# A change to a kernel

A Trainium2 kernel in raw Bass. Each change is traced through the code before it is run; then its result is given, and at the end why.

## The inputs

From the reference program:

~~~python
kernel_name = 'mk_xattn_ffn_d4_seqx_r4_9b000d'
~~~

The reference program's inputs, by name, type and shape:

~~~text
x: float32 [4, 512, 256]
ctx_1024: float32 [4, 512, 256]
fside_BxSxS2_0: float32 [4, 512, 512]
mask_1x1xSxS2_ik0: int32 [1, 1, 512, 512]
mask_1x1xSxS2_ic1: int32 [1, 1, 512, 512]
L0_xattn_wq: float32 [256, 256]
L0_xattn_bq: float32 [256]
L0_xattn_wk: float32 [256, 256]
L0_xattn_bk: float32 [256]
L0_xattn_wv: float32 [256, 256]
L0_xattn_bv: float32 [256]
L0_xattn_wo: float32 [256, 256]
L0_xattn_bo: float32 [256]
L0_ffn_gate_w: float32 [16, 256]
L0_ffn_w1: float32 [16, 256, 1024]
L0_ffn_w2: float32 [16, 1024, 256]
L1_xattn_w_q: float32 [256, 1024]
L1_xattn_b_q: float32 [1024]
L1_xattn_w_k: float32 [256, 1024]
L1_xattn_b_k: float32 [1024]
L1_xattn_w_v: float32 [256, 1024]
L1_xattn_b_v: float32 [1024]
L1_xattn_w_o: float32 [1024, 256]
L1_xattn_b_o: float32 [256]
L1_xattn_ln_g: float32 [256]
L1_xattn_ln_b: float32 [256]
L1_ffn_gate_w: float32 [32, 256]
L1_ffn_gate_b: float32 [32]
L1_ffn_w1: float32 [32, 257, 1024]
L1_ffn_w2: float32 [32, 1025, 256]
L2_xattn_Wq: float32 [256, 256]
L2_xattn_Wkv: float32 [512, 256]
L2_xattn_Wo: float32 [256, 256]
L2_ffn_gate_w: float32 [256, 8]
L2_ffn_bias: float32 [8]
L2_ffn_up_w: float32 [8, 256, 1024]
L2_ffn_up_b: float32 [8, 1024]
L2_ffn_down_w: float32 [8, 1024, 256]
L2_ffn_down_b: float32 [8, 256]
L2_ffn_sw_up: float32 [256, 1024]
L2_ffn_sb_up: float32 [1024]
L2_ffn_sw_down: float32 [1024, 256]
L2_ffn_sb_down: float32 [256]
L3_xattn_Wk: float32 [256, 256]
L3_xattn_bk: float32 [256]
L3_xattn_Wv: float32 [256, 256]
L3_xattn_bv: float32 [256]
L3_xattn_Wo: float32 [256, 256]
L3_xattn_bo: float32 [256]
L3_xattn_gammas: float32 [16, 1, 1]
L3_ffn_U1: float32 [256, 64]
L3_ffn_V1: float32 [64, 1024]
L3_ffn_b1: float32 [1024]
L3_ffn_U2: float32 [1024, 64]
L3_ffn_V2: float32 [64, 256]
L3_ffn_b2: float32 [256]
~~~

## The kernel

This version passes the check below. Parts that the changes do not touch are left out, as marked.

~~~python
from contextlib import ExitStack
import numpy as np
import concourse.bass as bass
from concourse import mybir
F32 = mybir.dt.float32
BF16 = mybir.dt.bfloat16
I32 = mybir.dt.int32
U32 = mybir.dt.uint32
ALU = mybir.AluOpType
ACT = mybir.ActivationFunctionType
AX = mybir.AxisListType
ds = bass.ds
P = 128
B, S, D = 4, 512, 256
N = B * S
NT = N // P
TB = S // P
KD = D // P
H = 16
# ... lines 20 to 23 left out
        self.nc, self.dram, self.ctx = nc, dram, ctx
# ... lines 25 to 33 left out
    def sb(self, ctx, name, shape, dt):
        return ctx.enter_context(self.nc.sbuf_tensor(name, shape, dt))
    def ps(self, ctx, name, shape, dt):
        return ctx.enter_context(self.nc.psum_tensor(name, shape, dt))
    def sem(self, name):
        self.layer_sems.append(self.nc.alloc_semaphore(name=name))
        return self.layer_sems[-1]
# ... lines 41 to 48 left out
            def _(pool):
                for first, end in zip(starts, ends):
                    pool.sem_clear(range(first, end))
# ... lines 52 to 57 left out
    nc, dram = c.nc, c.dram
# ... lines 59 to 61 left out
        def _(sp):
            x = dram["x"].rearrange("(t p) d -> p t d", p=P)
            for n in range(B):
                sp.dma_start(c.x[:, n * TB:(n + 1) * TB, :], x[:, n * TB:(n + 1) * TB, :]).then_inc(x_loaded[n], 16)
            sp.dma_start(c.ident[:], dram["ident"]).then_inc(c.resident_loaded, 16)
            sp.dma_start(c.ctxT[:], dram["ctxT"].rearrange("(k p) t -> p k t", p=P)).then_inc(c.resident_loaded, 16)
# ... lines 68 to 80 left out
def layer_norm(c, owner, tag, loads=None, prepare=None):
    nc = c.nc
    c.xn = c.sb(owner, tag + "x_normed", [P, NT, D], F32)
    c.xnT = c.sb(owner, tag + "x_normed_T", [P, KD, N], F32)
# ... lines 85 to 97 left out
                def _(sp):
                    loads(sp)
# ... lines 100 to 140 left out
def project_split(c, ctx, tag, jobs, weights_loaded, n_loads, dest, rope=None):
    nc = c.nc
    NJ = len(jobs)
    R = 4
# ... lines 145 to 227 left out
            def _(pool):
                with pool.Fori(0, B) as b:
                    for j in range(NJ):
                        n = b * NJ + (j + 1)
                        pool.wait_ge(mid_done, n)
                        nc.gpsimd.tensor_tensor(parts[:, j % R, 2, :], rest[:, j % R, :], parts[:, j % R, 1, :],
                                                ALU.subtract).then_inc(lo_done, 1)
# ... lines 235 to 269 left out
                def _(act):
                    beside[0](act)
                @block.gpsimd
                def _(pool):
                    beside[1](pool)
# ... lines 275 to 291 left out
def wait_pos(eng, sem, value):
    if not isinstance(value, int) or value > 0:
        eng.wait_ge(sem, value)
# ... lines 295 to 317 left out
    LOADS = 16 * (len(QB) + len(KB))
# ... lines 319 to 324 left out
        pT = c.sb(ctx, tag + "probs_T", [P, 2, TB, S], F32)
# ... lines 326 to 344 left out
        s2_done, p_done = c.sem(tag + "s2_done"), c.sem(tag + "p_done")
        o_done, o_read, rden_done = (c.sem(tag + n) for n in ("o_done", "o_read", "rden_done"))
# ... lines 347 to 583 left out
def grouped(eng, body):
    U = B * H
# ... lines 586 to 592 left out
def attention16(c, tag, qs, ks, vaug, o_dram, mask=None):
    nc = c.nc
    dk, HD, U, RING, G = 16, 16 * H, B * H, 8, 4
    VW, PW = dk + 1, 32
    NG = U // G
    QB, KB = [0, 0, 1, 1, 0, 2], [0, 1, 0, 1, 2, 0]
    ROWS = 6 * dk
    LOADS = 16 * (len(QB) + len(KB))
# ... lines 601 to 605 left out
        pT = c.sb(ctx, tag + "probs_T", [P, RING, TB, S], F32)
# ... lines 607 to 618 left out
        s2_done, p_done = c.sem(tag + "s2_done"), c.sem(tag + "p_done")
        o_done, o_read, rden_done = (c.sem(tag + n) for n in ("o_done", "o_read", "rden_done"))
# ... lines 621 to 833 left out
def output_projection(c, tag, HD, o_dram, wo, bo, loads, weights_loaded, n_loads, ln=None, eps=1e-6):
# ... lines 835 to 842 left out
        turned, copied, summed, added = (c.sem(tag + n) for n in ("o_turned", "o_copied", "o_summed", "o_added"))
# ... lines 844 to 856 left out
            def _(sp):
                for t in range(NT):
                    wait_pos(sp, turned, t - 3)
                    sp.dma_start(o[:, t % 4, :], o_dram[t * P:(t + 1) * P, :]).then_inc(o_loaded[t % 4], 16)
                    if t == 1:
                        loads(sp)
# ... lines 863 to 935 left out
def attention_layer(c, tag, dk, names, scale, mask=None, rope=False, ln=None):
    nc, dram = c.nc, c.dram
    HD = H * dk
# ... lines 939 to 944 left out
        loaded = c.sem(tag + "w_loaded")
# ... lines 946 to 1013 left out
    nc, dram = c.nc, c.dram
# ... lines 1015 to 1020 left out
        def loads(sp):
            sp.dma_start(wo[:], dram[wo_n].rearrange("(k p) n -> p k n", p=P)).then_inc(out_loaded, 16)
            if bo_n:
                sp.dma_start(bo[:], dram[bo_n].partition_broadcast(P)).then_inc(out_loaded, 16)
            if ln:
                for t, name in zip(lnp, ln):
                    sp.dma_start(t[:], dram[name].partition_broadcast(P)).then_inc(out_loaded, 16)
        output_projection(c, tag, HD, o_dram, wo, bo[:] if bo_n else None, loads, out_loaded, n, lnp)
def prepare_all_masked(c, tag, vw, vaug, mask_set):
    nc = c.nc
    mq, mT, am, vsum = mask_set
    W = H * vw
# ... lines 1033 to 1039 left out
            def _(dve):
                nc.vector.memset(onesf[:], 1.0).then_inc(ones_set, 1)
                nc.vector.tensor_reduce(count[:], mq[:], AX.X, ALU.max).then_inc(counted, 1)
                dve.wait_ge(counted, 1)
                nc.vector.tensor_scalar(am[:], count[:], 0.0, None, ALU.is_lt)
                dve.wait_ge(done, 1)
                nc.vector.tensor_copy(vsum[:].rearrange("p (b w) -> p b w", b=B), vs[:, :, 0:W])
# ... lines 1047 to 1071 left out
def expert_weights(c, ctx, tag, NW=3, FT=8):
# ... lines 1073 to 1077 left out
def expert_blocks(c, tag, blocks, NB, disp, eout, w1, w2, gelu, biases=None, expert_of=None, ring=None, ahead=0):
    nc = c.nc
    FT = 8
# ... lines 1081 to 1084 left out
    NW, M = 3, 6
    with ExitStack() as ctx:
# ... lines 1087 to 1089 left out
        hT = c.sb(ctx, tag + "hiddenT", [P, 2, FT, NB], F32)
# ... lines 1091 to 1099 left out
        turned, copied, h_done, g_done, o_done, o_copied = (
            c.sem(tag + n) for n in ("e_turned", "e_copied", "h_done", "g_done", "eo_done", "eo_copied"))
# ... lines 1102 to 1108 left out
        def there(u):
            return not isinstance(u, int) or 0 <= u < blocks
        with nc.Block() as block:
# ... lines 1112 to 1206 left out
            def _(act):
                def body(u, i):
# ... lines 1209 to 1213 left out
                    for j in range(FT // 2):
                        act.wait_ge(h_done, u * (FT // 2) + (j + 1))
                        if biases:
                            for f in (2 * j, 2 * j + 1):
                                nc.scalar.activation(hT[:, i % 2, f, :], hp[:, j, f % 2, 0:NB], gelu,
                                                     bias=b1s[:, i % NW, f:f + 1]).then_inc(g_done, 1)
# ... lines 1220 to 1276 left out
def top1_experts(c):
    nc, dram = c.nc, c.dram
    tag = "L0f_"
    E, CAP = 16, 160
# ... lines 1281 to 1284 left out
    with ExitStack() as ctx:
# ... lines 1286 to 1289 left out
        with ExitStack() as lctx:
# ... lines 1291 to 1301 left out
            lg, onehot, ex, pre_a, pre_b = big
# ... lines 1303 to 1311 left out
            loaded, zeroed, cleared, lg_done, chain, exp_asked, exp_done, asked, rdone, put_ready = (
                c.sem(tag + n) for n in ("loaded", "zeroed", "cleared", "lg_done", "chain", "exp_asked",
                                               "exp_done", "ranks_asked", "ranks_done", "put_ready"))
# ... lines 1315 to 1356 left out
                def _(act):
                    act.wait_ge(exp_asked, 1)
                    nc.scalar.activation(ex[:], ex[:], ACT.Exp).then_inc(exp_done, 1)
# ... lines 1360 to 1406 left out
                def _(pool):
                    for t in range(NT):
                        nc.gpsimd.indirect_dma_start(
                            got[:, t, :], None, eout, bass.IndirectOffsetOnAxis(slot_get[:, t:t + 1], 0)
                        ).then_inc(fetched[t], 16)
                @block.vector
                def _(dve):
                    for t in range(NT):
                        dve.wait_ge(fetched[t], 16)
                        nc.vector.scalar_tensor_tensor(c.x[:, t, :], got[:, t, :], weight[:, t:t + 1], c.x[:, t, :],
                                                       ALU.mult, ALU.add).then_inc(renewed, 1)
                        tile_stats(c, dve, renewed, t)
def expert_choice(c):
    nc, dram = c.nc, c.dram
    tag = "L1f_"
    E, F, FT = 32, 1024, 8
    G, J, W = E // 4, 4, 32
    N1, N2 = 8, 4
    with ExitStack() as ctx:
# ... lines 1426 to 1439 left out
        with ExitStack() as lctx:
            gate = c.sb(lctx, tag + "gate", [P, KD, E], F32)
            gate_b = c.sb(lctx, tag + "gate_b", [P, 1], F32)
            loaded = c.sem(tag + "loaded")
# ... lines 1444 to 1454 left out
            lg, ex, rest = (c.sb(lctx, tag + n, [P, S], F32) for n in ("lg", "ex", "rest"))
# ... lines 1456 to 1466 left out
                def _(pool):
                    nc.gpsimd.memset(mu[:], 0.0).then_inc(mu_cleared, 1)
# ... lines 1469 to 1491 left out
                def _(act):
                    act.wait_ge(nm_done, 1)
                    nc.scalar.activation(ex[:], lg[:], ACT.Exp, bias=nm[:], accum_out=den[:]).then_inc(ex_done, 1)
# ... lines 1495 to 1514 left out
        with ExitStack() as ectx:
            h = c.sb(ectx, tag + "h", [P, 2, F], F32)
            hb = c.sb(ectx, tag + "hT_biased", [P, 2, J, FT, B], F32)
            hT = c.sb(ectx, tag + "hT", [P, 2, J, FT, W], F32)
            b2 = c.sb(ectx, tag + "b2", [P, G, D], F32)
            stage = c.sb(ectx, tag + "stage", [P, G, D], F32)
            o = c.sb(ectx, tag + "o_by_batch", [P, B, D], F32)
            hps = c.ps(ectx, tag + "hps", [P, 2, F], F32)
            tps = c.ps(ectx, tag + "htps", [P, FT, P], F32)
            ops = c.ps(ectx, tag + "ops", [P, 2, 512], F32)
            b2_loaded, o_cleared, hT_cleared = (c.sem(tag + n) for n in ("b2_loaded", "o_cleared", "hT_cleared"))
            h_done, h_left, h_right, hT_done, b_done, g_done, o_done, o_staged, o_moved, summed, added = (
                c.sem(tag + n) for n in ("h_done", "h_left", "h_right", "hT_done", "b_done", "g_done", "o_done",
                                         "o_staged", "o_moved", "summed", "added"))
            HF = F // 2
            with nc.Block() as block:
# ... lines 1531 to 1550 left out
                def _(pool):
                    nc.gpsimd.memset(hT[:], 0.0).then_inc(hT_cleared, 1)
                    nc.gpsimd.memset(o[:], 0.0).then_inc(o_cleared, 1)
# ... lines 1554 to 1619 left out
                def _(dve):
                    dve.wait_ge(b1_loaded, 16)
                    dve.wait_ge(b2_loaded, 16)
                    for g in range(G):
# ... lines 1624 to 1628 left out
                        if g >= 2:
                            dve.wait_ge(g_done, g - 1)
# ... lines 1631 to 1634 left out
                        one.then_inc(b_done, 1)
                        dve.wait_ge(o_done, g + 1)
                        nc.vector.tensor_tensor(stage[:, g, :], ops[:, g % 2, 0:D], b2[:, g, :], ALU.add
                                                ).then_inc(o_staged, 1)
                    for t in range(NT):
                        dve.wait_ge(summed, t + 1)
                        nc.vector.tensor_tensor(c.x[:, t, :], c.x[:, t, :], ops[:, t % 2, 0:D], ALU.add
                                                ).then_inc(added, 1)
                        tile_stats(c, dve, added, t)
def low_rank_ffn(c):
# ... lines 1645 to 1739 stand in the diff
    E, F, FT, BLK = 8, 1024, 8, 128
    NBLK = (2 * N + E * (BLK - 1)) // BLK
# ... lines 1742 to 1747 left out
    with ExitStack() as ctx:
# ... lines 1749 to 1754 left out
        bias = c.sb(ctx, tag + "bias", [P, E], F32)
# ... lines 1756 to 1758 left out
        loaded = c.sem(tag + "loaded")
        def loads(sp):
            sp.dma_start(gate[:], dram["L2_gate"].rearrange("(k p) e -> p k e", p=P)).then_inc(loaded, 16)
            sp.dma_start(bias[:], dram["L2_bias"].partition_broadcast(P)).then_inc(loaded, 16)
            sp.dma_start(tri[:], dram["tri"]).then_inc(loaded, 16)
            sp.dma_start(iota[:], dram["iota16"]).then_inc(loaded, 16)
            sp.dma_start(starts[:], dram["block_starts"][:, 0:NBLK]).then_inc(loaded, 16)
            shared.loads(sp)
        layer_norm(c, ctx, tag, loads)
        with ExitStack() as rctx:
# ... lines 1769 to 1785 left out
            hps = c.ps(rctx, tag + "shps", [P, 4, 512], F32)
            ops = c.ps(rctx, tag + "sops", [P, 2, 512], F32)
            zeroed, cleared, lgT_done, lgT_copied, lg_done, chain, sg_asked, sg_done, asked, rdone, put_ready = (
# ... lines 1789 to 1793 left out
                def _(sp):
                    sp.wait_ge(zeroed, 1)
                    for r in range(0, SL, ZR * P):
                        sp.dma_start(disp[r:r + ZR * P, :].rearrange("(p r) d -> p (r d)", p=P), zero[:]
                                     ).then_inc(cleared, 16)
# ... lines 1799 to 1836 left out
                def _(act):
                    act.wait_ge(sg_asked, 1)
                    nc.scalar.activation(lg[:], lg[:], ACT.Sigmoid).then_inc(sg_done, 1)
                    act.wait_ge(shared.loaded, 64)
                    for b in range(3):
                        shared.gelu(act, hps, b)
# ... lines 1843 to 1908 left out
        with ExitStack() as gctx:
# ... lines 1910 to 1912 left out
            hps = c.ps(gctx, tag + "late_shps", [P, 4, 512], F32)
            ops = c.ps(gctx, tag + "late_sops", [P, 2, 512], F32)
            fetched = [c.software_sem(f"{tag}fetched{n}") for n in range(4)]
            added, summed, bigs, plus, recips, renewed = (
                c.sem(tag + n) for n in ("added", "y_first", "y_bigs", "y_plus", "y_recips", "x_renewed"))
            with nc.Block() as block:
                @block.gpsimd
                def _(pool):
                    for t in range(NT):
                        wait_pos(pool, added, t - 3)
                        for j in range(2):
                            nc.gpsimd.indirect_dma_start(
                                got[j][:, t % 4, :], None, eout, bass.IndirectOffsetOnAxis(slots[j][:, t:t + 1], 0)
                            ).then_inc(fetched[t % 4], 16)
                @block.tensor
                def _(pe):
                    shared.down(pe, ops, 2)
                    shared.up(pe, hps, 3, range(FT))
                    shared.down(pe, ops, 3)
                @block.scalar
                def _(act):
                    shared.gelu(act, hps, 3)
# ... lines 1935 to 1970 left out
class SharedExpert:
# ... lines 1972 to 1975 left out
        self.b1 = c.sb(ctx, tag + "sb1", [P, 8], F32)
        self.b2 = c.sb(ctx, tag + "sb2", [P, D], F32)
        self.b2s = c.sb(ctx, tag + "sb2s", [P, D], F32)
        self.hT = c.sb(ctx, tag + "shT", [P, 2, 8, S], F32)
        self.loaded = c.sem(tag + "s_loaded")
        self.h_done, self.g_done, self.o_done, self.added, self.scaled = (
            c.sem(tag + n) for n in ("s_h_done", "s_g_done", "s_o_done", "s_added", "s_scaled"))
    def loads(self, sp):
        dram = self.c.dram
        sp.dma_start(self.w1[:], dram["L2_sw1"].rearrange("(k p) r -> p k r", p=P)).then_inc(self.loaded, 16)
        sp.dma_start(self.w2[:], dram["L2_sw2"].rearrange("(f p) r -> p f r", p=P)).then_inc(self.loaded, 16)
        sp.dma_start(self.b1[:], dram["L2_sb1"]).then_inc(self.loaded, 16)
        sp.dma_start(self.b2[:], dram["L2_sb2"].partition_broadcast(P)).then_inc(self.loaded, 16)
# ... lines 1989 to 2020 left out
def distance_weights(c, ctx, tag, apart, gamma):
    nc, dram = c.nc, c.dram
    distance = c.sb(ctx, tag + "distance", [P, TB, S], F32)
    gam, neg, low, e, pos = (c.sb(ctx, f"{tag}gamma{n}", [P, H], F32) for n in range(5))
    loaded = [c.sem(f"{tag}pd_loaded{b}") for b in range(B)]
    cl, sig_done, exp_done, chain, e_asked, e_done, l_asked, l_done = (
# ... lines 2027 to 2030 left out
    def loads(sp):
        for b in range(B):
            sp.dma_start(batch(b), dram["pdiff"][b * S:(b + 1) * S, :].rearrange("(t p) k -> p t k", p=P)
                         ).then_inc(loaded[b], 16)
        sp.dma_start(distance[:], dram["distance"].rearrange("(t p) k -> p t k", p=P)).then_inc(cl, 16)
        sp.dma_start(gam[:], dram["gammas"].partition_broadcast(P)).then_inc(cl, 16)
# ... lines 2037 to 2052 left out
    def vector(dve):
# ... lines 2054 to 2058 left out
        dve.wait_ge(e_done, 1)
# ... lines 2060 to 2070 left out
def distance_attention(c, tag, qs, ks, vaug, o_dram, mask, apart, gamma):
    nc = c.nc
    dk = 16
    HD = H * dk
# ... lines 2075 to 2080 stand in the diff
    LOADS = 12 * 16
    mq, am, vsum, row_mask = mask
    with ExitStack() as ctx:
        qst = c.sb(ctx, tag + "q_stack", [P, RING, S], BF16)
        kst = c.sb(ctx, tag + "k_stack", [P, RING, S], BF16)
        nm1 = c.sb(ctx, tag + "nm1", [P, F], F32)
        rl, mx2, nm2 = (c.sb(ctx, tag + n, [P, F], F32) for n in ("rl", "mx2", "nm2"))
# ... lines 2088 to 2094 stand in the diff
        vsu = c.sb(ctx, tag + "v_sum_pair", [P, 2, 2, VW], F32)
        pick = c.sb(ctx, tag + "pick", [P, 2, VW], F32)
        oT = c.sb(ctx, tag + "o_turned", [P, S], F32)
        amr = c.sb(ctx, tag + "all_masked_row", [P, TB, P], F32)
        rdm = c.sb(ctx, tag + "rdm", [P, TB, 2], F32)
        osb = c.sb(ctx, tag + "o_batch", [P, 2 * TB, HD], F32)
        sA = c.ps(ctx, tag + "scores", [P, TB, 512], F32)
# ... lines 2102 to 2115 stand in the diff
        def run(eng, body):
            for k in range(-2, 8):
# ... lines 2118 to 2123 left out
        def there(u):
            return not isinstance(u, int) or 0 <= u < U
        with nc.Block() as block:
            @block.sync
            def _(sp):
                def load_group(g):
                    b, hg, half = g // 4, g % 4, g % 2
                    if g >= 2:
                        sp.wait_ge(b_done, 16 * (g - 1))
# ... lines 2133 to 2219 left out
            def _(pool):
                def values(u, i, g):
                    wait_pos(pool, o_done, g + (-1))
                    b, h, q = u // H, u % H, i % 4 // 2
                    nc.gpsimd.tensor_copy(vsu[:, q, i % 2, :], vsum[:, ds(u * VW, VW)])
# ... lines 2225 to 2239 stand in the diff
                                            ALU.min)
                    nc.gpsimd.tensor_scalar(nm2[:, f:f + 2], mx2[:, f:f + 2], -1.0, -MASKED_L3 * 1e-6, ALU.mult,
                                            ALU.min).then_inc(mhi_done, 1)
                    pool.wait_ge(mhi_done, u * 2 + (half + 1))
# ... lines 2244 to 2255 stand in the diff
                        if there(k + 1):
                            distance(k + 1, (i + 1) % 8, half)
                        if there(k + (-2)):
                            max_parts(k + (-2), (i - 2) % 8, half)
                pool.wait_ge(cleared, 1)
                run(pool, body)
            @block.scalar
            def _(act):
                def first_exp(u, i, t):
                    f = (i % 4) * TB + t
                    act.wait_ge(m_done, u * TB + (t + 1))
# ... lines 2267 to 2288 stand in the diff
                        wait_pos(act, w_done, g + (-1))
                    nc.scalar.activation(pT[:, i % 4, :, t * P:(t + 1) * P], tp[:], ACT.Exp).then_inc(p_done, 1)
                def turned_copy(g):
                    act.wait_ge(w_done, g + 1)
                    wait_pos(act, o_done, g)
                    nc.scalar.copy(oT[:], op[:]).then_inc(oT_copied, 1)
                def body(k, i, g):
                    for t in range(TB):
                        u, iu, tt = tile_at(k, i, t, 6)
                        if there(u):
                            first_exp(u, iu, tt)
                        u, iu, tt = tile_at(k, i, t, -12)
                        if there(u):
                            last_exp(u, iu, tt, g + (-1 if i % 2 else -2))
# ... lines 2303 to 2312 stand in the diff
                act.wait_ge(cleared, 1)
                run(act, body)
            @block.vector
            def _(dve):
                nc.vector.memset(amr[:], 0.0)
                nc.vector.memset(vst[:], 0.0)
# ... lines 2319 to 2326 stand in the diff
                def maxima(u, i, t):
                    f = (i % 4) * TB + t
                    dve.wait_ge(a_done, u * TB + (t + 1))
                    nc.vector.tensor_reduce(nm1[:, f:f + 1], sA[:, t, :], AX.X, ALU.max, negate=True
                                            ).then_inc(m_done, 1)
                def behind(u, i, t):
                    f = (i % 4) * TB + t
                    dve.wait_ge(e_done, u * TB + (t + 1))
                    wait_pos(dve, t_done, u * TB + (t + 1 - F))
                    nc.vector.tensor_tensor_scan(fz[:, f, :], ex[:, t, :], sA[:, t, 0:1].to_broadcast([P, S + 1]), 0.0,
                                                 ALU.add, ALU.bypass).then_inc(f_done, 1)
                def share(u, i, half):
                    f = (i % 4) * TB + 2 * half
                    dve.wait_ge(f_done, u * TB + (2 * half + 2))
                    nc.vector.reciprocal(rl[:, f:f + 2], fz[:, f:f + 2, S]).then_inc(rl_done, 1)
# ... lines 2342 to 2359 stand in the diff
                    dve.wait_ge(rd_done, g * 2 + 1)
                    nc.vector.tensor_tensor(rdm[:], rdm[:], row_mask[:].unsqueeze(2).to_broadcast([P, TB, 2]), ALU.mult
# ... lines 2362 to 2365 left out
                    to = osb[:, ds((b % 2) * TB, TB), ds(h * dk, 2 * dk)].rearrange("p t (h d) -> p t h d", h=2)
                    one = nc.vector.tensor_tensor(to, o4[:, :, :, 0:dk],
                                                  rdm[:].unsqueeze(3).to_broadcast([P, TB, 2, dk]), ALU.mult)
# ... lines 2369 to 2376 stand in the diff
                        if t == 3 and i % 2 and there(k + (-4)):
                            outputs(g + (-2))
                        u, iu, tt = tile_at(k, i, t, -8)
                        if there(u):
                            faded(u, iu, tt)
                        u, iu, tt = tile_at(k, i, t, 4)
                        if there(u) and t % 2:
# ... lines 2384 to 2388 left out
def distance_layer(c):
    nc, dram = c.nc, c.dram
# ... lines 2391 to 2395 left out
    with ExitStack() as ctx:
# ... lines 2397 to 2402 left out
        gamma = c.sb(ctx, tag + "neg_gamma", [P, H], F32)
        loaded = c.sem(tag + "w_loaded")
        with ExitStack() as wctx:
# ... lines 2406 to 2413 left out
            def loads(sp):
# ... lines 2415 to 2440 left out
            def _(sp):
                sp.dma_start(out.rearrange("(t p) d -> p t d", p=P), c.x[:]).then_inc(stored, 16)
                sp.wait_ge(stored, 16)
# ... lines 2444 to 2476 left out
def host_layout(i):
# ... lines 2478 to 2515 left out
    last = np.zeros((4, 32, 8, D), np.float32)
# ... lines 2517 to 2529 left out
    d["mask1"] = a(i["mask_1x1xSxS2_ic1"].reshape(S, S)[:, ::-1])
# ... lines 2531 to 2537 stand in the diff
    d["L3_U1"], d["L3_V1"], d["L3_b1"] = i["L3_ffn_U1"], i["L3_ffn_V1"], cols(i["L3_ffn_b1"])
    d["L3_U2"], d["L3_V2"], d["L3_b2"] = i["L3_ffn_U2"], i["L3_ffn_V2"], i["L3_ffn_b2"]
# ... lines 2540 to 2547 left out
    arrays, dram = {}, {}
    for name, v in host_layout(inputs).items():
        arrays[f"in_{name}"] = v
        dram[name] = nc.dram_tensor(f"in_{name}", v.shape, mybir.dt.from_np(v.dtype), kind="ExternalInput").ap()
# ... lines 2552 to 2555 left out
~~~

## The check

Each version is built for the chip and then run in the instruction-level simulator with its race detector on. The run must end, and the outputs must be finite and agree with the reference within bounds. A version can fail by a data race, a semaphore race, a deadlock, NaN or inf, wrong values, a read of memory that it has not written, or a refusal by the build. The simulator fills memory that was never written with NaN and refuses most reads of bytes that still belong to an earlier tile.

## Change 1, to the kernel above

~~~diff
--- before.py
+++ after.py
@@ -1645,95 +1645,112 @@
     nc, dram = c.nc, c.dram
     tag = "L3f_"
     F, FT, R = 1024, 8, 64
+    G = B // 2
     with ExitStack() as ctx:
-        layer_norm(c, ctx, tag)
         u1 = c.sb(ctx, tag + "u1", [P, KD, R], F32)
-        v1 = c.sb(ctx, tag + "v1", [R, F], F32)
+        v1 = c.sb(ctx, tag + "v1", [P, F], F32)
         b1 = c.sb(ctx, tag + "b1", [P, FT], F32)
         u2 = c.sb(ctx, tag + "u2", [P, FT, R], F32)
-        v2 = c.sb(ctx, tag + "v2", [R, D], F32)
+        v2 = c.sb(ctx, tag + "v2", [P, D], F32)
         b2 = c.sb(ctx, tag + "b2", [P, D], F32)
-        pT = c.sb(ctx, tag + "pT", [R, 2, S], F32)
-        hT = c.sb(ctx, tag + "hT", [P, FT, S], F32)
-        qT = c.sb(ctx, tag + "qT", [R, 2, S], F32)
+        loaded = c.sem(tag + "loaded")
+        def loads(sp):
+            sp.dma_start(u1[:], dram["L3_U1"].rearrange("(k p) r -> p k r", p=P)).then_inc(loaded, 16)
+            sp.dma_start(b1[:], dram["L3_b1"]).then_inc(loaded, 16)
+            sp.dma_start(u2[:], dram["L3_U2"].rearrange("(f p) r -> p f r", p=P)).then_inc(loaded, 16)
+            for h in range(2):
+                sp.dma_start(v1[h * R:(h + 1) * R, :], dram["L3_V1"]).then_inc(loaded, 16)
+                sp.dma_start(v2[h * R:(h + 1) * R, :], dram["L3_V2"]).then_inc(loaded, 16)
+            sp.dma_start(b2[:], dram["L3_b2"].partition_broadcast(P)).then_inc(loaded, 16)
+        LOADS = 16 * 8
+        layer_norm(c, ctx, tag, loads)
+        pT = c.sb(ctx, tag + "pT", [P, G, S], F32)
+        hT = c.sb(ctx, tag + "hT", [P, 4, 2, S], F32)
+        qT = c.sb(ctx, tag + "qT", [P, G, S], F32)
         pps = c.ps(ctx, tag + "pps", [P, 512], F32)
-        hps = c.ps(ctx, tag + "hps", [P, 4, 512], F32)
+        hps = c.ps(ctx, tag + "hps", [P, 2, 2, 512], F32)
         qps = c.ps(ctx, tag + "qps", [P, 512], F32)
         ops = c.ps(ctx, tag + "ops", [P, 2, 512], F32)
-        loaded, p_done, p_copied, h_done, g_done, q_done, q_copied, o_done, added = (
-            c.sem(tag + n) for n in ("loaded", "p_done", "p_copied", "h_done", "g_done", "q_done", "q_copied",
-                                          "o_done", "added"))
+        p_done, p_copied, h_done, g_done, q_done, q_copied, o_done, added = (
+            c.sem(tag + n) for n in ("p_done", "p_copied", "h_done", "g_done", "q_done", "q_copied", "o_done", "added"))
         biased = c.sem(tag + "x_biased")
         with nc.Block() as block:
-            @block.sync
-            def _(sp):
-                sp.dma_start(u1[:], dram["L3_U1"].rearrange("(k p) r -> p k r", p=P)).then_inc(loaded, 16)
-                sp.dma_start(v1[:], dram["L3_V1"]).then_inc(loaded, 16)
-                sp.dma_start(b1[:], dram["L3_b1"]).then_inc(loaded, 16)
-                sp.dma_start(u2[:], dram["L3_U2"].rearrange("(f p) r -> p f r", p=P)).then_inc(loaded, 16)
-                sp.dma_start(v2[:], dram["L3_V2"]).then_inc(loaded, 16)
-                sp.dma_start(b2[:], dram["L3_b2"].partition_broadcast(P)).then_inc(loaded, 16)
             @block.tensor
             def _(pe):
-                def low_rank(b):
+                def low_rank(g):
+                    wait_pos(pe, p_copied, g)
                     for k in range(KD):
-                        last = nc.tensor.matmul(pps[0:R, :], u1[:, k, :], c.xnT[:, k, b * S:(b + 1) * S],
-                                                start=(k == 0), stop=(k == KD - 1))
+                        for h in range(2):
+                            b = 2 * g + h
+                            last = nc.tensor.matmul(pps[h * R:(h + 1) * R, :], u1[:, k, :],
+                                                    c.xnT[:, k, b * S:(b + 1) * S], start=(k == 0), stop=(k == KD - 1))
                     last.then_inc(p_done, 1)
-                pe.wait_ge(loaded, 96)
-                low_rank(0)
-                for b in range(B):
-                    pe.wait_ge(p_copied, b + 1)
-                    for f in range(FT):
-                        n = b * FT + f
-                        wait_pos(pe, g_done, n - 3)
-                        nc.tensor.matmul(hps[:, n % 4, :], v1[:, f * P:(f + 1) * P], pT[:, b % 2, :], start=True,
-                                         stop=True).then_inc(h_done, 1)
-                        if f >= 2:
-                            pe.wait_ge(g_done, n - 1)
-                            nc.tensor.matmul(qps[0:R, :], u2[:, f - 2, :], hT[:, f - 2, :], start=(f == 2), stop=False)
-                    for f in (FT - 2, FT - 1):
-                        pe.wait_ge(g_done, b * FT + f + 1)
-                        last = nc.tensor.matmul(qps[0:R, :], u2[:, f, :], hT[:, f, :], start=False,
-                                                stop=(f == FT - 1))
-                    last.then_inc(q_done, 1)
-                    if b + 1 < B:
-                        low_rank(b + 1)
-                    pe.wait_ge(q_copied, b + 1)
-                    for t in range(TB):
-                        n = b * TB + t
-                        wait_pos(pe, added, n - 1)
-                        nc.tensor.matmul(ops[:, n % 2, 0:D], qT[:, b % 2, t * P:(t + 1) * P], v2[:], start=True,
-                                         stop=True).then_inc(o_done, 1)
+                def widen(g, f):
+                    n = g * FT + f
+                    wait_pos(pe, g_done, n - 1)
+                    for h in range(2):
+                        last = nc.tensor.matmul(hps[:, n % 2, h, :], v1[h * R:(h + 1) * R, f * P:(f + 1) * P],
+                                                pT[h * R:(h + 1) * R, g, :], start=True, stop=True)
+                    last.then_inc(h_done, 1)
+                def narrow(g, f):
+                    n = g * FT + f
+                    pe.wait_ge(g_done, n + 1)
+                    if f == 0:
+                        wait_pos(pe, q_copied, g)
+                    for h in range(2):
+                        last = nc.tensor.matmul(qps[h * R:(h + 1) * R, :], u2[:, f, :], hT[:, n % 4, h, :],
+                                                start=(f == 0), stop=(f == FT - 1))
+                    if f == FT - 1:
+                        last.then_inc(q_done, 1)
+                def back(g, t):
+                    pe.wait_ge(q_copied, g + 1)
+                    wait_pos(pe, added, 2 * (g * TB + t))
+                    for h in range(2):
+                        last = nc.tensor.matmul(ops[:, h, 0:D], qT[h * R:(h + 1) * R, g, t * P:(t + 1) * P],
+                                                v2[h * R:(h + 1) * R, :], start=True, stop=True)
+                    last.then_inc(o_done, 1)
+                pe.wait_ge(loaded, LOADS)
+                for g in range(G):
+                    low_rank(g)
+                pe.wait_ge(p_copied, 1)
+                for n in range(G * FT + 2):
+                    g, f = n // FT, n % FT
+                    if n < G * FT:
+                        if g and f == 0:
+                            pe.wait_ge(p_copied, g + 1)
+                        widen(g, f)
+                    if n >= 2:
+                        narrow((n - 2) // FT, (n - 2) % FT)
+                    if g and 4 <= f < 4 + TB and n < G * FT:
+                        back(g - 1, f - 4)
+                for t in range(TB):
+                    back(G - 1, t)
             @block.scalar
             def _(act):
-                act.wait_ge(loaded, 96)
-                for b in range(B):
-                    wait_pos(act, q_done, b)
-                    for f in range(FT):
-                        n = b * FT + f
-                        act.wait_ge(h_done, n + 1)
-                        nc.scalar.activation(hT[:, f, :], hps[:, n % 4, :], ACT.Gelu_apprx_tanh, bias=b1[:, f:f + 1]
-                                             ).then_inc(g_done, 1)
+                act.wait_ge(loaded, LOADS)
+                for n in range(G * FT):
+                    g, f = n // FT, n % FT
+                    act.wait_ge(h_done, n + 1)
+                    nc.scalar.activation(hT[:, n % 4, :, :], hps[:, n % 2, :, :], ACT.Gelu_apprx_tanh,
+                                         bias=b1[:, f:f + 1]).then_inc(g_done, 1)
             @block.vector
             def _(dve):
-                dve.wait_ge(loaded, 96)
+                dve.wait_ge(loaded, LOADS)
+                for g in range(G):
+                    dve.wait_ge(p_done, g + 1)
+                    nc.vector.tensor_copy(pT[:, g, :], pps[:]).then_inc(p_copied, 1)
                 nc.vector.tensor_tensor(c.x[:], c.x[:], b2[:].unsqueeze(1).to_broadcast([P, NT, D]), ALU.add
                                         ).then_inc(biased, 1)
                 dve.wait_ge(biased, 1)
-                dve.wait_ge(p_done, 1)
-                nc.vector.tensor_copy(pT[:, 0, :], pps[0:R, :]).then_inc(p_copied, 1)
-                for b in range(B):
-                    dve.wait_ge(q_done, b + 1)
-                    nc.vector.tensor_copy(qT[:, b % 2, :], qps[0:R, :]).then_inc(q_copied, 1)
-                    if b + 1 < B:
-                        dve.wait_ge(p_done, b + 2)
-                        nc.vector.tensor_copy(pT[:, (b + 1) % 2, :], pps[0:R, :]).then_inc(p_copied, 1)
+                for g in range(G):
+                    dve.wait_ge(q_done, g + 1)
+                    nc.vector.tensor_copy(qT[:, g, :], qps[:]).then_inc(q_copied, 1)
                     for t in range(TB):
-                        n = b * TB + t
-                        dve.wait_ge(o_done, n + 1)
-                        nc.vector.tensor_tensor(c.x[:, n, :], c.x[:, n, :], ops[:, n % 2, 0:D], ALU.add
-                                                ).then_inc(added, 1)
+                        dve.wait_ge(o_done, g * TB + t + 1)
+                        for h in range(2):
+                            n = (2 * g + h) * TB + t
+                            nc.vector.tensor_tensor(c.x[:, n, :], c.x[:, n, :], ops[:, h, 0:D], ALU.add
+                                                    ).then_inc(added, 1)
 def top2_experts(c):
     nc, dram = c.nc, c.dram
     tag = "L2f_"
@@ -2075,6 +2092,7 @@
     VW, PW = dk + 1, 32
     U = B * H
     RING = 8
+    FLOOR = 11.512925464970229
     F = 16
     QPART, KPART = [0, 0, 1, 1, 0, 2], [0, 1, 0, 1, 2, 0]
     ROWS = 6 * dk
@@ -2088,7 +2106,9 @@
         nmp = c.sb(ctx, tag + "neg_max_parts", [P, F, 2], BF16)
         ex = c.sb(ctx, tag + "first_exp", [P, TB, S + 1], F32)
         fz = c.sb(ctx, tag + "fade", [P, F, S + 1], F32)
-        tiny = c.sb(ctx, tag + "tiny", [P, 1], F32)
+        power = c.sb(ctx, tag + "power", [P, 2], F32)
+        floor = c.sb(ctx, tag + "floor", [P, 2], F32)
+        lrl, srl, gs = (c.sb(ctx, tag + n, [P, F], F32) for n in ("ln_rl", "root_rl", "gamma_scaled"))
         gate = c.sb(ctx, tag + "gate", [P, TB], F32)
         pT = c.sb(ctx, tag + "probs_T", [P, 4, TB, S], F32)
         vst = c.sb(ctx, tag + "v_pair", [P, 2, TB, 2, PW], F32)
@@ -2102,14 +2122,14 @@
         sB = c.ps(ctx, tag + "scores_again", [P, 2, 512], F32)
         tp = c.ps(ctx, tag + "probs_tp", [P, TB, P], F32)
         op = c.ps(ctx, tag + "o_acc", [P, 512], F32)
-        names = ("a_done m_done e_done f_done rl_done y_done ln_done z_done eff_done clip_done clip2_done b_done sf_done "
+        names = ("a_done m_done e_done f_done rl_done y_done lrl_done srl_done gs_done z_done relu_done eff_done b_done sf_done "
                  "mhi_done parts_done t_done p_done v_ready w_done oT_copied o_done rd_done o_read cleared half_free am_turned "
                  "am_ready"
                  ).split()
         sm = {n: c.sem(tag + n) for n in names}
         group_loaded = [c.sem(f"{tag}group_loaded{i}") for i in range(2)]
         o_stored = [c.sem(f"{tag}o_stored{i}") for i in range(2)]
-        (a_done, m_done, e_done, f_done, rl_done, y_done, ln_done, z_done, eff_done, clip_done, clip2_done, b_done,
+        (a_done, m_done, e_done, f_done, rl_done, y_done, lrl_done, srl_done, gs_done, z_done, relu_done, eff_done, b_done,
          sf_done, mhi_done, parts_done, t_done, p_done, v_ready, w_done, oT_copied, o_done, rd_done, o_read,
          cleared, half_free, am_turned, am_ready) = (sm[n] for n in names)
         o4 = op[:, 0:TB * 2 * VW].rearrange("p (t h d) -> p t h d", h=2, t=TB)
@@ -2225,15 +2245,14 @@
                     nc.gpsimd.tensor_copy(vst[:, q, :, i % 2, 0:VW],
                                           vaug[:, ds(b * TB, TB), ds(h, 1), :].rearrange("p t o d -> p t (o d)")
                                           ).then_inc(v_ready, 1)
-                def clip(u, i):
-                    f = (i % 4) * TB + 2
-                    nc.gpsimd.tensor_scalar(fz[:, f:f + 2, 0:S], fz[:, f:f + 2, 0:S], 1e-5, None, ALU.max
-                                            ).then_inc(clip2_done, 1)
                 def distance(u, i, half):
                     f = (i % 4) * TB + 2 * half
                     pool.wait_ge(f_done, u * TB + (2 * half + 2))
                     w = apart[:, ds((u // H) * TB + 2 * half, 2), :]
                     nc.gpsimd.tensor_tensor(fz[:, f:f + 2, 0:S], fz[:, f:f + 2, 0:S], w, ALU.mult).then_inc(y_done, 1)
+                    pool.wait_ge(y_done, u * 2 + (half + 1))
+                    nc.gpsimd.tensor_tensor(fz[:, f:f + 2, 0:S], fz[:, f:f + 2, 0:S],
+                                            power[:].unsqueeze(2).to_broadcast([P, 2, S]), ALU.pow).then_inc(z_done, 1)
                 def max_parts(u, i, half):
                     f = (i % 4) * TB + 2 * half
                     nc.gpsimd.tensor_scalar(nmp[:, f:f + 2, 0], mx2[:, f:f + 2], -1.0, -MASKED_L3 * 1e-6, ALU.mult,
@@ -2244,12 +2263,8 @@
                     nc.gpsimd.tensor_tensor(nmp[:, f:f + 2, 1], nm2[:, f:f + 2], nmp[:, f:f + 2, 0], ALU.subtract
                                             ).then_inc(parts_done, 1)
                 def body(k, i, g):
-                    if there(k + (-1)):
-                        pool.wait_ge(eff_done, k)
                     if there(k + (-2)):
                         values(k + (-2), (i - 2) % 8, g + (-1))
-                    if there(k + (-1)):
-                        clip(k + (-1), (i - 1) % 8)
                     for half in range(2):
                         if there(k + (-2)):
                             pool.wait_ge(sf_done, k * TB + (2 * half + 2 - 2 * TB))
@@ -2267,22 +2282,23 @@
                     wait_pos(act, f_done, u * TB + (t - 3))
                     nc.scalar.activation(ex[:, t, 1:S + 1], sA[:, t, :], ACT.Exp, bias=nm1[:, f:f + 1]
                                          ).then_inc(e_done, 1)
-                def log(u, i, half):
-                    act.wait_ge(y_done, u * 2 + (half + 1))
-                    act.wait_ge(rl_done, u * 2 + (half + 1))
+                def root_of_share(u, i):
+                    f = (i % 4) * TB
+                    act.wait_ge(rl_done, u * 2 + 2)
+                    nc.scalar.activation(lrl[:, f:f + TB], rl[:, f:f + TB], ACT.Ln).then_inc(lrl_done, 1)
+                    act.wait_ge(lrl_done, u + 1)
+                    nc.scalar.activation(srl[:, f:f + TB], lrl[:, f:f + TB], ACT.Exp, scale=0.5).then_inc(srl_done, 1)
+                def above_floor(u, i, half):
+                    act.wait_ge(z_done, u * 2 + (half + 1))
+                    act.wait_ge(gs_done, u + 1)
                     for f in range((i % 4) * TB + 2 * half, (i % 4) * TB + 2 * half + 2):
-                        nc.scalar.activation(fz[:, f, 0:S], fz[:, f, 0:S], ACT.Ln, bias=tiny[:], scale=rl[:, f:f + 1]
-                                             ).then_inc(ln_done, 1)
-                def root(u, i):
-                    f = (i % 4) * TB
-                    act.wait_ge(ln_done, u * TB + TB)
-                    nc.scalar.activation(fz[:, f:f + TB, 0:S], fz[:, f:f + TB, 0:S], ACT.Exp, scale=0.5
-                                         ).then_inc(z_done, 1)
+                        nc.scalar.activation(fz[:, f, 0:S], fz[:, f, 0:S], ACT.Relu, bias=floor[:, 0:1],
+                                             scale=gs[:, f:f + 1]).then_inc(relu_done, 1)
                 def effect(u, i):
                     f = (i % 4) * TB
-                    act.wait_ge(z_done, u + 1)
-                    nc.scalar.activation(fz[:, f:f + TB, 0:S], fz[:, f:f + TB, 0:S], ACT.Exp,
-                                         scale=gamma[:, ds(u % H, 1)]).then_inc(eff_done, 1)
+                    act.wait_ge(relu_done, u * TB + TB)
+                    nc.scalar.activation(fz[:, f:f + TB, 0:S], fz[:, f:f + TB, 0:S], ACT.Exp, bias=floor[:, 1:2]
+                                         ).then_inc(eff_done, 1)
                 def last_exp(u, i, t, g):
                     act.wait_ge(t_done, u * TB + (t + 1))
                     if t == 0:
@@ -2303,10 +2319,10 @@
                         if t == 1 and i % 2 and there(k + (-4)):
                             turned_copy(g + (-2))
                         if there(k):
-                            if t < 2:
-                                log(k, i, t)
-                            elif t == 2:
-                                root(k, i)
+                            if t == 0:
+                                root_of_share(k, i)
+                            elif t < 3:
+                                above_floor(k, i, t - 1)
                             else:
                                 effect(k, i)
                 nc.scalar.preload_act_table_set("natural_log_exp_and_others")
@@ -2319,8 +2335,10 @@
                 for h in range(2):
                     nc.vector.tensor_tensor(pick[:, h, :], c.ident[:, 2 * h * PW:2 * h * PW + VW],
                                             c.ident[:, (2 * h + 1) * PW:(2 * h + 1) * PW + VW], ALU.add)
-                nc.vector.memset(ex[:, :, 0:1], 0.0)
-                nc.vector.memset(tiny[:], 1e-18).then_inc(cleared, 1)
+                nc.vector.memset(ex[:, :, 0:1], 1e-18)
+                nc.vector.memset(power[:], 0.5)
+                nc.vector.memset(floor[:, 0:1], FLOOR)
+                nc.vector.memset(floor[:, 1:2], -FLOOR).then_inc(cleared, 1)
                 dve.wait_ge(cleared, 1)
                 dve.wait_ge(am_turned, 1)
                 nc.vector.tensor_copy(amr[0:1, :, :].rearrange("p t q -> p (t q)"), op[0:1, :]).then_inc(am_ready, 1)
@@ -2342,18 +2360,16 @@
                 def faded(u, i, t):
                     f = (i % 4) * TB + t
                     if t == 0:
-                        dve.wait_ge(clip_done, u + 1)
-                    if t == 2:
-                        dve.wait_ge(clip2_done, u + 1)
+                        dve.wait_ge(eff_done, u + 1)
                     dve.wait_ge(b_done, u * TB + (t + 1))
                     nc.vector.memset(gate[:, t:t + 1], 0.0)
                     nc.vector.tensor_tensor_reduce(fz[:, f, 0:S], fz[:, f, 0:S], sB[:, t % 2, :], 1.0, -3e38,
                                                    ALU.mult, ALU.max, mx2[:, f:f + 1]).then_inc(sf_done, 1)
-                def clip(u, i):
+                def gammas(u, i):
                     f = (i % 4) * TB
-                    dve.wait_ge(eff_done, u + 1)
-                    nc.vector.tensor_scalar(fz[:, f:f + 2, 0:S], fz[:, f:f + 2, 0:S], 1e-5, None, ALU.max
-                                            ).then_inc(clip_done, 1)
+                    dve.wait_ge(srl_done, u + 1)
+                    nc.vector.tensor_scalar(gs[:, f:f + TB], srl[:, f:f + TB], gamma[:, ds(u % H, 1)], None, ALU.mult
+                                            ).then_inc(gs_done, 1)
                 def outputs(g):
                     dve.wait_ge(o_done, g + 1)
                     nc.vector.reciprocal(rdm[:], o4[:, :, :, dk]).then_inc(rd_done, 1)
@@ -2369,8 +2385,8 @@
                     one.then_inc(o_read, 1)
                 def body(k, i, g):
                     for t in range(TB):
-                        if t == 3 and there(k + (-1)):
-                            clip(k + (-1), (i - 1) % 8)
+                        if t == 1 and there(k):
+                            gammas(k, i)
                         u, iu, tt = tile_at(k, i, t, 4)
                         if there(u):
                             behind(u, iu, tt)
@@ -2531,7 +2547,7 @@
     d["pdiff"] = a(i["fside_BxSxS2_0"].reshape(N, S)[:, ::-1])
     d["gammas"] = i["L3_xattn_gammas"].reshape(H)
     at = np.arange(S, dtype=np.float32)
-    d["distance"] = np.abs(at[:, None] - at[None, ::-1])
+    d["distance"] = np.maximum(np.abs(at[:, None] - at[None, ::-1]), np.float32(1e-18))
     first = np.ones(S, np.float32)
     first[0] = 0.0
     d["row_mask"] = cols(first)
~~~

### Trace

1. Inventory, in diff order.
 - `low_rank_ffn`: batches are paired (G = 2). `v1`, `v2`, `pT`, `qT` grow to 128 partitions; `hT` becomes `[P, 4, 2, S]`, `hps` `[P, 2, 2, 512]`; weights load inside `layer_norm`, `LOADS = 128`; the PE, ACT and DVE streams are rewritten.
 - `distance_attention`: `FLOOR` appears; `tiny` gives way to `power`, `floor`, `lrl`, `srl`, `gs`.
 - Semaphores: `ln_done`, `clip_done`, `clip2_done` go; `lrl_done`, `srl_done`, `gs_done`, `relu_done` come; `z_done` moves to Pool, two per unit.
 - Pool: `clip` and its `eff_done` wait go; `distance` gains a `pow`.
 - ACT: `log`/`root` become `root_of_share`/`above_floor`; `effect` takes a bias.
 - DVE: new memsets, `faded` waits on `eff_done`, `clip` becomes `gammas` at t = 1.
 - Host: `d["distance"]` is floored at 1e-18.

2. Weights. DMAs on `loaded`: u1, b1, u2, two v1, two v2, b2, which is 8 × 16 = 128 = `LOADS`. The tiles and semaphore exist before `layer_norm(c, ctx, tag, loads)`, as in `top2_experts`. Both halves of `v1` and `v2` are written before any read, since PE, ACT and DVE all wait for 128.

3. PSUM in the FFN. Banks: pps 1, hps 4, qps 1, ops 2, total 8, as before. Does interleaving two accumulation groups in pps lose partial sums? Order is (k0,h0 start), (k0,h1 start), (k1,h0), (k1,h1). The h1 `start` writes partitions 64–127. The Trainium skill's PSUM page says the clear covers the bank only on the 32-partition quadrants written, so quadrants 0–1 keep their bits. `narrow` has the same shape over eight f. Both sums survive.

4. Row tiles. `widen` contracts partitions 0–63, then 64–127; operands start on matching partitions. Can two row tiles meet in one bank? Outputs are `hps[:, n % 2, h, :]`, a bank per h; `back` uses `ops[:, h, 0:D]`, likewise. A bank is always written by the same row tile, so there is no meeting.

5. FFN counts. low_rank(0), then `wait_pos(pe, p_copied, 1)`, then low_rank(1): DVE copies both before the bias add, so no circle. At n = 2, widen waits g_done ≥ 1, freeing bank pair 0 from n = 0. At n = 9, narrow(0,7) raises `q_done`. At n = 10, narrow(1,0) needs g_done 9 and q_copied 1, which DVE can give. At n = 12..15, back(0,0..3) needs `added` 0, 2, 4, 6. After n = 17, back(1,0..3) needs 8, 10, 12, 14. DVE adds two per back, with tile `(2 * g + h) * TB + t`: each of 16 tiles once.

6. Does ACT overwrite `hT[:, n % 4]` while narrow(n-4) reads it? ACT waits `h_done` n + 1, raised by widen(n), issued after narrow(n-3). The TensorE page states that matmuls start and complete in program order, so the earlier reads are over. The two-bank GELU source is 1024 fp32 elements, under ScalarE's 4K PSUM limit.

7. Distance arithmetic. Old: max(exp(γ·sqrt(rl·y + 1e-18)), 1e-5). New: `srl` = exp(0.5·ln rl), `gs` = srl·γ, relu(gs·z + 11.5129), exp of that minus 11.5129. As exp(-11.5129) = 1e-5, this is the same clipped value with z = sqrt(y). The sum's first column is 1e-18 and distance at least 1e-18, so y is about 1e-36 times the weight in `apart`, above fp32's smallest normal (1.2e-38) for a weight near one. The lines building `apart` are left out, though the old `Ln` already required non-negative y. `rl` is the reciprocal of a sum that includes the maximum's exp of 1, so its Ln is finite.

8. New operands. `power` is `[P, 2]`, broadcast to `[P, 2, S]`, matching the fz slice; all SBUF, so Pool may read it. Whether Pool takes `pow` in a tensor_tensor, the Trainium skill does not say; nothing printed forbids it. `power` and `floor` are written before the DVE memset that raises `cleared`, which Pool and ACT await. The `gamma` column, formerly a register-offset ACT scale, is now a `[P, 1]` DVE scalar, a legal operand kind. The Relu reads its scale and bias as `[P, 1]`, and the ScalarE page puts relu in every table set.

9. Handshakes for unit u. The pow waits `y_done` 2u+half+1. `root_of_share` waits `rl_done` 2u+2, and the second ACT waits `lrl_done`. `gammas` waits `srl_done` u+1. `above_floor` waits `z_done` 2u+half+1 and `gs_done` u+1. Four Relus per unit make `relu_done` 4u+4, what `effect` awaits. `faded` at t = 0 waits `eff_done` u+1, covering all four tiles.

10. Reuse four units later. `rl`: DVE rewrites it after `gammas(u)` waited on `srl_done`. `srl`: ACT rewrites it after `gs_done`. `gs`: DVE rewrites it after `faded(u)` saw `eff_done`. Does dropping Pool's `eff_done` wait expose nmp? `max_parts(k-2)` overwrites unit k-6; it waits `sf_done`, and DVE's earlier `behind(k-2)` waited `t_done` of unit k-6 (`t + 1 - F`). The chain holds it. `values` still waits `o_done`.

11. Is there a circle through DVE's earlier wait? DVE body k, t = 1 waits on ACT body k, t = 0. That ACT step needs first_exp tile 4k+6, last_exp tile 4k-12 and `rl_done` 2k+2 (DVE body k-1). last_exp(k-3,0) needs Pool body k-1 half 0, which needs `sf_done` and `f_done` from DVE body k-1, t ≤ 1, which in turn needs ACT body k-1, t = 0: strictly earlier. At k = 0, body -1 has already produced unit 0's shares. ACT t = 1 needs `gammas(k)`, which comes first in DVE's t = 1. The offset of `maxima` and the PE stream are left out; `behind` already needs first_exp's results with two tiles of lead, so nothing printed closes a cycle.

12. Weighing. No fault follows from the printed lines. The riskiest new access is Pool's second in-place pass over `fz` followed by ACT's Relu, closed by `pool.wait_ge(y_done, ...)` and `act.wait_ge(z_done, u * 2 + (half + 1))`. Residual doubt lies in Pool's `pow` and the unseen PE order. The forecast is that the version passes.

Verdict before the run: it passes the check (chance of passing: 77 in 100).

### Result

The version passed the check. It also gave the right result on a Trainium2 chip.

## Why change 1 passed

A near version failed with a data race:

~~~text
RaceCondition: Single-core race (core 0)
READ(L3x_fade) without proper synchronization with prior op WRITE(L3x_fade) which is Pool instruction #337, but this READ is only synchronized with Pool instructions through #336.
Prior Instruction I-18753 :  PL TensorTensor wait:S[L3x_y_done]>=1 out=[dt.float32@L3x_fade_set:[[8208, 128], [513, 2], [1, 512]]] in=[dt.float32@L3x_fade_set:[[8208, 128], [513, 2], [1, 512]], dt.float32@L3x_power_set:[[2, 128], [1, 2], [0, 512]]] op=AluOpType.pow  update:S[L3x_z_done]++1
[cut]
~~~

From that version to this one (the hunks that bear on the fault; 10 others are left out):

~~~diff
--- before.py
+++ after.py
@@ -2289,20 +2283,21 @@
                     nc.scalar.activation(ex[:, t, 1:S + 1], sA[:, t, :], ACT.Exp, bias=nm1[:, f:f + 1]
                                          ).then_inc(e_done, 1)
-                def log(u, i, half):
-                    act.wait_ge(y_done, u * 2 + (half + 1))
-                    act.wait_ge(rl_done, u * 2 + (half + 1))
+                def root_of_share(u, i):
+                    f = (i % 4) * TB
+                    act.wait_ge(rl_done, u * 2 + 2)
+                    nc.scalar.activation(lrl[:, f:f + TB], rl[:, f:f + TB], ACT.Ln).then_inc(lrl_done, 1)
+                    act.wait_ge(lrl_done, u + 1)
+                    nc.scalar.activation(srl[:, f:f + TB], lrl[:, f:f + TB], ACT.Exp, scale=0.5).then_inc(srl_done, 1)
+                def above_floor(u, i, half):
+                    act.wait_ge(z_done, u * 2 + (half + 1))
+                    act.wait_ge(gs_done, u + 1)
                     for f in range((i % 4) * TB + 2 * half, (i % 4) * TB + 2 * half + 2):
-                        nc.scalar.activation(fz[:, f, 0:S], fz[:, f, 0:S], ACT.Ln, bias=tiny[:], scale=rl[:, f:f + 1]
-                                             ).then_inc(ln_done, 1)
-                def root(u, i):
-                    f = (i % 4) * TB
-                    act.wait_ge(ln_done, u * TB + TB)
-                    nc.scalar.activation(fz[:, f:f + TB, 0:S], fz[:, f:f + TB, 0:S], ACT.Exp, scale=0.5
-                                         ).then_inc(z_done, 1)
+                        nc.scalar.activation(fz[:, f, 0:S], fz[:, f, 0:S], ACT.Relu, bias=floor[:, 0:1],
+                                             scale=gs[:, f:f + 1]).then_inc(relu_done, 1)
                 def effect(u, i):
                     f = (i % 4) * TB
-                    act.wait_ge(z_done, u + 1)
-                    nc.scalar.activation(fz[:, f:f + TB, 0:S], fz[:, f:f + TB, 0:S], ACT.Exp,
-                                         scale=gamma[:, ds(u % H, 1)]).then_inc(eff_done, 1)
+                    act.wait_ge(relu_done, u * TB + TB)
+                    nc.scalar.activation(fz[:, f:f + TB, 0:S], fz[:, f:f + TB, 0:S], ACT.Exp, bias=floor[:, 1:2]
+                                         ).then_inc(eff_done, 1)
                 def last_exp(u, i, t, g):
                     act.wait_ge(t_done, u * TB + (t + 1))
@@ -2325,8 +2320,8 @@
                             turned_copy(g + (-2))
                         if there(k):
-                            if t < 2:
-                                log(k, i, t)
-                            elif t == 2:
-                                root(k, i)
+                            if t == 0:
+                                root_of_share(k, i)
+                            elif t < 3:
+                                above_floor(k, i, t - 1)
                             else:
                                 effect(k, i)
~~~

The place most easily broken is the second in-place pass of Pool over `fz`: a multiply that raises `y_done`, then the `pow` that raises `z_done`. ACT must not read the tile between the two. In this version `above_floor` opens with `act.wait_ge(z_done, u * 2 + (half + 1))`. Only the `pow` increments `z_done`, twice per unit, so the count is exact. `act.wait_ge(gs_done, u + 1)` covers the scale, and `effect` waits for four Relus through `relu_done`.

The near version already had the `pow`, but its `log` still opened with `act.wait_ge(y_done, u * 2 + (half + 1))`. The message names the prior write, Pool #337, I-18753, op `pow`, waiting `y_done>=1` and updating `z_done`; the read was synchronized only through #336, likely the multiply. The reader is cut off; it is likely the `ACT.Ln` activation in `log`.

That version also let ACT's `root` increment `z_done`, so `effect`'s `z_done` wait of `u + 1` could be met by Pool's `pow`. No message reports that (not run), and the new lines remove it.

The deciding rule, that a reader on another engine must be synchronized with the last writer, not only with an earlier one, comes from the message and the code.

The trace in hindsight. The forecast was right. Steps 9 and 12 decided it: they name the `z_done` wait after Pool's second pass as the line that holds.

One slip in step 8: "`power` and `floor` are written before the DVE memset that raises `cleared`". The second column of `floor` is written by that very memset, `nc.vector.memset(floor[:, 1:2], -FLOOR).then_inc(cleared, 1)`; the wait still covers it. The other recounts hold, among them 8 × 16 = 128, 8 banks, and the `added` waits 8 to 14.

Step 10 on `nmp` and step 11 lean on PE lines left out, and step 7 on the unprinted lines building `apart`. The pass and the chip result settle the doubt about Pool's `pow`; the order of the unseen streams raised no complaint in this run.

To carry over. When an engine gains a second in-place pass over a tile, check that each reader on another engine waits, directly or through a chain of waits, for the completion of the last pass, and that no other engine's increment can meet that wait in its place.
